# A change to a kernel

A Trainium2 kernel in raw Bass. Each change is traced through the code before it is run; then its result is given, and at the end why.

## The inputs

From the reference program:

~~~python
kernel_name = 'mk_conv_preact_d2_conv_nhwc128_f325e6'
~~~

The reference program's inputs, by name, type and shape:

~~~text
x: float32 [8, 32, 128, 128]
L0_conv_weight_real: float32 [32, 32, 128, 65]
L0_conv_weight_imag: float32 [32, 32, 128, 65]
L1_conv_norm1_w: float32 [1]
L1_conv_norm1_b: float32 [1]
L1_conv_Kcw: float32 [1, 32, 32, 17, 2]
L1_conv_Ksw: float32 [32, 1]
L1_conv_Qcw: float32 [1, 32, 32, 17, 2]
L1_conv_Qsw: float32 [32, 1]
L1_conv_Vcw: float32 [1, 32, 32, 17, 2]
L1_conv_Vsw: float32 [32, 1]
L1_conv_Pcw: float32 [32, 1, 64, 33, 2]
L1_conv_Psw: float32 [1, 32]
L1_conv_attn_w: float32 [1]
L1_conv_attn_b: float32 [1]
L1_conv_norm2_w: float32 [1]
L1_conv_norm2_b: float32 [1]
L1_conv_m0cw: float32 [1, 1, 64, 33, 2]
L1_conv_m0sw: float32 [1, 1]
L1_conv_m1cw: float32 [1, 1, 64, 33, 2]
L1_conv_m1sw: float32 [1, 1]
L1_conv_mon_w: float32 [1]
L1_conv_mon_b: float32 [1]
~~~

## The kernel

This version passes the check below. Parts that the changes do not touch are left out, as marked.

~~~python
from contextlib import ExitStack
import numpy as np
import concourse.bass as bass
from concourse import mybir
F32 = mybir.dt.float32
ALU = mybir.AluOpType
ACT = mybir.ActivationFunctionType
AX = mybir.AxisListType
B, T, N = 8, 32, 128
NH = 32
P = 128
NIMG = B * T
# ... lines 13 to 16 left out
JT = 9
CH = B
# ... lines 19 to 21 left out
PIX = N * N
EPS = 1e-5
# ... lines 24 to 27 left out
ROW_HF = np.array([QUARTERS[g][k] for g in range(4) for c in range(2) for k in range(KQ)])
# ... lines 29 to 38 left out
def shape_constants():
# ... lines 40 to 70 left out
    cov0 = np.where(ROW_HF == 0, 0.0, 1.0)[:, None] * np.ones((1, P))
    energy0 = cov0 * np.where(ROW_HF == -32, 0.5, 1.0)[:, None]
# ... lines 73 to 94 left out
        ("twos", np.full((P, P), 2.0)), ("mask", np.tile(np.eye(KQ), (P // KQ, 1))),
# ... lines 96 to 152 left out
def done(s, steps, by=1):
    return by * steps + begins(s)
def build(nc, x, w_all, consts, cat, weights, wat, out):
# ... lines 156 to 175 left out
    def free_all(eng):
        for s in pending:
            eng.sem_inc(s, START[s.name])
# ... lines 179 to 192 left out
    with whole:
        def keep(name, cols):
            return whole.enter_context(nc.sbuf_tensor(name, [P, cols], F32))
        cst = keep("cst", consts.shape[1])
        def K(name, lo=0, hi=P):
            a, n = cat[name]
            return cst[lo:hi, a:a + n]
        ps = [whole.enter_context(nc.psum_tensor(f"bank{i}", [P, 512], F32)) for i in range(8)]
        small = keep("small", wat["q_r"][0])
        coef, g_r, g_i = keep("coef", 2 * MF * NH), keep("g_r", NH * JT), keep("g_i", NH * JT)
# ... lines 203 to 206 left out
        def SM(name):
            return W(name, small, 0)
        gn_scale = keep("gn_scale", B)
        gn_shift = keep("gn_shift", B)
        early = ExitStack()
        qk = early.enter_context(nc.sbuf_tensor("qk", [P, vp_base - qk_base], F32))
        def linker(eng, link):
            count = [0]
            def run(ins):
                count[0] += 1
                ins.then_inc(link, 1)
                eng.wait_ge(link, count[0])
# ... lines 219 to 224 stand in the diff
            link(nc.vector.tensor_tensor(tmp, tmp, v, ALU.mult))
            link(nc.vector.tensor_scalar(tmp, tmp, -0.5, 1.5, ALU.mult, ALU.add))
            link(nc.vector.tensor_tensor(r, r, tmp, ALU.mult))
        with ExitStack() as st:
            def sb(name, cols):
                return st.enter_context(nc.sbuf_tensor(name, [P, cols], F32))
# ... lines 231 to 239 left out
            cols, grp, tmp = sb("s0_cols", 16), sb("s0_grp", 16), sb("s0_tmp", 8)
            const_in, col_ps, tot_ps, tot_sb = sem("const_in"), sem("s0_col_ps"), sem("s0_tot_ps"), sem("s0_tot_sb")
            x_in, summed = sem("s0_x_in", 8), sem("s0_summed", 8, 1)
            squared = sem("s0_squared", 8)
            lk, lk_w, col_sb, grp_ps, var_ready, root_ready = (
                sem("s0_" + n) for n in ("link", "link_w", "col_sb", "grp_ps", "var_ready", "root_ready"))
            with nc.Block() as block:
# ... lines 247 to 261 left out
                def _(act):
# ... lines 263 to 267 left out
                    act.wait_ge(var_ready, 1)
                    nc.scalar.activation(gn_scale[:, :], grp[:, 8:16], ACT.Sqrt).then_inc(root_ready, 1)
                @block.vector
                def _(dve):
                    tt, ts, stt = nc.vector.tensor_tensor, nc.vector.tensor_scalar, nc.vector.scalar_tensor_tensor
                    link_w = linker(dve, lk_w)
                    v3 = lambda t: t.rearrange("p (f n) -> p f n", n=NH)
                    bc = lambda name: SM(name).unsqueeze(1).broadcast_to([P, MF, NH])
# ... lines 276 to 279 left out
                    for c, op in (("r", ALU.add), ("i", ALU.subtract)):
                        z = VP("v_" + c)[:, 0:NH]
                        link_w(tt(z, z, VP("vrev_" + c), op))
                        link_w(ts(z, z, 0.5, None, ALU.mult))
# ... lines 284 to 289 left out
                    link_w(ts(c4[:, :, 0], h_r, K("is_re"), None, ALU.mult))
# ... lines 291 to 294 left out
                    dve.wait_ge(tot_ps, 1)
                    link = linker(dve, lk)
                    dve.wait_ge(tot_ps, 1)
# ... lines 298 to 304 left out
                    mean, var = grp[:, 0:8], grp[:, 8:16]
# ... lines 306 to 311 left out
                def _(pe):
# ... lines 313 to 316 left out
                            last = nc.tensor.matmul(ps[0][32 * q:32 * q + 32, :], K("ones")[:, 0:32], t[:, 512 * (q % 2):512 * (q % 2) + 512],
                                                    start=start, stop=stop, tile_position=(0, 32 * q))
# ... lines 319 to 327 left out
                    pe.wait_ge(summed[7], done(summed, T // 8))
                    pe.sem_inc(tot_ps, 1)
# ... lines 330 to 333 left out
                            last = nc.tensor.matmul(ps[2 + q][:, k:k + 1], tot[rows, k * N:(k + 1) * N], K("ident")[rows, 32 * q:32 * q + 1],
                                                    start=True, stop=True, tile_position=(32 * q, 0))
# ... lines 336 to 339 left out
        with ExitStack() as st:
            def sb(name, cols):
                return st.enter_context(nc.sbuf_tensor(name, [P, cols], F32))
# ... lines 343 to 363 left out
            with nc.Block() as block:
                @block.sync
                def _(sp):
# ... lines 367 to 379 left out
                    for n in range(4):
                        sp.wait_ge(stored[n], done(stored, T // 4, 128))
                @block.gpsimd
                def _(pool):
                    free_all(pool)
                    with pool.Fori(0, T // 4) as i:
                        for n in range(4):
# ... lines 387 to 389 left out
                            pool.sem_inc(edge_begun, 1)
# ... lines 391 to 429 left out
                def _(act):
# ... lines 431 to 436 left out
                    def odd(i, u):
                        act.wait_ge(*prev2(edge, i, u, 4))
                        for h in range(2):
# ... lines 440 to 442 left out
                            nc.scalar.copy(turned[u][:, h, 1], ps[6 + h][:, 0:ND]).then_inc(odd_sb[h][u], 1)
# ... lines 444 to 490 left out
        with ExitStack() as st:
            def sb(name, cols):
                return st.enter_context(nc.sbuf_tensor(name, [P, cols], F32))
# ... lines 494 to 513 left out
            sym_r, sym_i, tmp = (sb("s2_" + n, NH * JT) for n in ("sym_r", "sym_i", "tmp"))
            def QK(name):
                return W(name, qk, qk_base)
            with nc.Block() as block:
                @block.sync
                def _(sp):
# ... lines 520 to 534 left out
                    with sp.Fori(1, STEPS // 2) as i:
                        for u in range(2):
                            for done in (made_act, made_dve):
                                sp.wait_ge(done[GROUPS - 1], 2 * i + u - 1)
# ... lines 539 to 541 left out
                def _(pool):
                    free_all(pool)
                    nc.gpsimd.memset(mov[:, :], 0.0).then_inc(cleared, 1)
                    with pool.Fori(0, STEPS // 2) as i:
                        for u in range(2):
# ... lines 547 to 552 left out
                            pool.sem_inc(res_free[u], 1)
# ... lines 554 to 567 left out
                def make(eng, copy, scale, f, done, i, u, g):
# ... lines 569 to 575 left out
                    scale(mv[p0 + 32:p0 + 64, :, f, 1, :, js], rv[u][p0:p0 + 32, :, :, js], -1.0).then_inc(done[g], 1)
                def group(g):
                    return ps[g][:, 0:32 * GJ].rearrange("p (j f a b) -> p f a b j", f=2, a=2, b=B)
                def copy_plus(i, u, g):
# ... lines 580 to 582 left out
                    nc.scalar.copy(plus[g][:, :].rearrange("p (a b j) -> p a b j", a=2, b=B), group(g)[:, 0]).then_inc(plus_sb[g], 1)
# ... lines 584 to 626 left out
                def _(dve):
                    link = linker(dve, lk)
                    tt, ts = nc.vector.tensor_tensor, nc.vector.tensor_scalar
# ... lines 630 to 656 left out
        with ExitStack() as st:
            def sb(name, cols):
                return st.enter_context(nc.sbuf_tensor(name, [P, cols], F32))
# ... lines 660 to 666 left out
            grp, tmp = sb("s3_grp", 512), sb("s3_tmp", 256)
# ... lines 668 to 670 left out
            zeroed, tot_ps, lk, var_ready, root_ready = (sem("s3_" + n) for n in ("zeroed", "tot_ps", "link", "var_ready", "root_ready"))
            with nc.Block() as block:
# ... lines 673 to 692 left out
                def _(pe):
# ... lines 694 to 716 left out
                    for h in range(2):
                        pe.wait_ge(added[h][0], done(added[h], T // 2))
                        pe.wait_ge(added[h][1], done(added[h], T // 2))
                    pe.wait_ge(summed, done(summed, T))
                    pe.wait_ge(sqsummed, done(sqsummed, T))
                    for k in range(2):
                        nc.tensor.matmul(ps[4 + k][:, :], K("ones"), acc[:, k * 512:(k + 1) * 512], start=True, stop=True)
                        last = nc.tensor.matmul(ps[6 + k][:, :], K("ones"), acq[:, k * 512:(k + 1) * 512], start=True, stop=True)
                    last.then_inc(tot_ps, 1)
                @block.scalar
                def _(act):
                    def halves(i, u):
                        for h in range(2):
                            act.wait_ge(*now(col_ps[h], i, u))
                            act.wait_ge(*prev2(row_ps[h], i, u))
                            nc.scalar.copy(half[u][h][:, :], ps[2 * u + h][:, :]).then_inc(col_sb[h][u], 1)
# ... lines 733 to 745 left out
                    for u in range(2):
                        act.wait_ge(stored[u], done(stored, T // 2, 16))
                    act.wait_ge(var_ready, 1)
                    nc.scalar.activation(gn2_scale[:, :], grp[:, 256:512], ACT.Sqrt).then_inc(root_ready, 1)
                @block.vector
                def _(dve):
# ... lines 752 to 770 left out
                    dve.wait_ge(tot_ps, 1)
# ... lines 772 to 776 left out
                    mean, var = grp[:, 0:256], grp[:, 256:512]
# ... lines 778 to 787 left out
        img_sum, img_sumsq = keep("img_sum", NIMG), keep("img_sumsq", NIMG)
# ... lines 789 to 795 left out
        def images(tile, i, u, lo=0, hi=B):
# ... lines 797 to 814 left out
        def copy_rows(eng, copy, scale, i, u, h, rf, row_ps, row_sb, col_ps):
# ... lines 816 to 822 left out
            copy(turned[:, :, :, 1, :], v[:, :, :, 0, :]).then_inc(row_sb[h], 1)
        with ExitStack() as st:
            def sb(name, cols):
                return st.enter_context(nc.sbuf_tensor(name, [P, cols], F32))
# ... lines 827 to 921 left out
        with ExitStack() as st:
            def sb(name, cols):
                return st.enter_context(nc.sbuf_tensor(name, [P, cols], F32))
            mean, ex2, r, r_tmp = (sb("s5_" + n, 2) for n in ("mean", "ex2", "r", "r_tmp"))
# ... lines 926 to 934 left out
            stat_ps, var_ready, root_ready, lk, lkp, padded, r_spread, r_ps = (
# ... lines 936 to 951 left out
            with nc.Block() as block:
# ... lines 953 to 957 left out
                def _(pe):
# ... lines 959 to 966 left out
                    nc.tensor.matmul(ps[0][:, 0:NIMG], K("ones"), r_diag[:, :], start=True, stop=True).then_inc(r_ps, 1)
# ... lines 968 to 1002 left out
                def _(act):
                    nc.scalar.copy(LU3[0:64, :, :], U3[0:64, 0:17:2, :]).then_inc(packed, 1)
                    act.wait_ge(var_ready, 1)
                    nc.scalar.activation(r[:, :], ex2[:, :], ACT.Sqrt).then_inc(root_ready, 1)
                    nc.scalar.copy(LU3[64:128, 0:8, :], U3[0:64, 1:17:2, :]).then_inc(packed, 1)
# ... lines 1008 to 1028 left out
                def _(pool):
# ... lines 1030 to 1037 left out
                    pool.sem_inc(padded, 1)
                @block.vector
                def _(dve):
                    link = linker(dve, lk)
                    tt, ts = nc.vector.tensor_tensor, nc.vector.tensor_scalar
                    link(nc.vector.memset(img_sum[:, :], 0.0))
                    nc.vector.tensor_scalar_mul(img_sum[0:1, :], spec_u[0:1, 0:NIMG], float(PIX)).then_inc(means_in, 1)
# ... lines 1045 to 1051 left out
                    for gb in range(2):
                        ts(r_diag[:, gb * P:(gb + 1) * P], K("ident"), r[:, gb:gb + 1], None, ALU.mult).then_inc(r_spread, 1)
                    dve.wait_ge(sym_ps, 1)
                    ts(O3[:, MF - 1, :], ps[2][:, 0:NIMG], 1.0 / 128, None, ALU.mult).then_inc(weighted, 1)
# ... lines 1056 to 1063 left out
                    dve.sem_inc(low_ready, 1)
# ... lines 1065 to 1092 left out
                    dve.wait_ge(taken, done(taken, TU))
# ... lines 1094 to 1103 left out
                    dve.sem_inc(shifted, 1)
# ... lines 1105 to 1109 left out
                    dve.sem_inc(turned_probs, 1)
# ... lines 1111 to 1128 left out
                    dve.sem_inc(mix_ready, 1)
# ... lines 1130 to 1133 left out
                        link(nc.vector.scalar_tensor_tensor(m, m, r[:, gb:gb + 1], K("ident"), ALU.mult, ALU.add))
        turned.close()
        end_stage()
        with ExitStack() as st:
            def sb(name, cols):
                return st.enter_context(nc.sbuf_tensor(name, [P, cols], F32))
# ... lines 1140 to 1148 left out
            col = [sb(f"s6_col{g}", P) for g in range(2)]
# ... lines 1150 to 1170 left out
            with nc.Block() as block:
                @block.gpsimd
                def _(pool):
# ... lines 1174 to 1188 left out
                    with pool.Fori(1, MF) as f:
                        for g in range(2):
# ... lines 1191 to 1193 left out
                            pool.sem_inc(prepared, 1)
                            prepare(f, g)
                @block.tensor
                def _(pe):
                    def apply_h(i, u, g, pair):
# ... lines 1199 to 1202 left out
                        pe.sem_inc(pair_begun, 1)
# ... lines 1204 to 1228 left out
                    def turn_back(i, u, g):
                        pe.wait_ge(*this(flat_sb[g], i, u))
                        pe.wait_ge(spec_sb[1 - g], i + g + begins(spec_sb))
                        nc.tensor.matmul(ps[7][:, g * P:(g + 1) * P], flat[g][:, :], K("ident"), start=True, stop=True).then_inc(turned_ps[g], 1)
# ... lines 1233 to 1260 left out
                def _(act):
                    def copy_flat(i, u, g):
                        act.wait_ge(*this(out_ps[g], i, u))
                        act.wait_ge(*so_far(turned_ps[g], i, u))
                        nc.scalar.copy(flat[g][:, :], ps[6][:, g * P:(g + 1) * P]).then_inc(flat_sb[g], 1)
                    def copy_spec(i, u, g):
                        act.wait_ge(*this(turned_ps[g], i, u))
                        nc.scalar.copy(spec_o[:, bass.ds((U * i + u) * NIMG + g * P, P)], ps[7][:, g * P:(g + 1) * P]).then_inc(spec_sb[g], 1)
# ... lines 1269 to 1289 left out
        conv_var = keep("conv_var", NIMG)
        conv = spec_u
        with ExitStack() as st:
            def sb(name, cols):
                return st.enter_context(nc.sbuf_tensor(name, [P, cols], F32))
# ... lines 1295 to 1300 left out
            g_in, t_ps, t_sb, y_ps, y_sb, j_ps, pr_sb, c_sb, sq_sb, e_ps = (
                sem("s8_" + n, 2, s) for n, s in (("g_in", 0), ("t_ps", 1), ("t_sb", 1), ("y_ps", 1), ("y_sb", 1), ("j_ps", 1),
# ... lines 1303 to 1307 left out
            with nc.Block() as block:
# ... lines 1309 to 1320 left out
                def _(pe):
# ... lines 1322 to 1325 left out
                            last = nc.tensor.matmul(ps[u][:, g * P:(g + 1) * P], gs[u][:, g * P:(g + 1) * P], K("ident"),
                                                    start=True, stop=True)
                        last.then_inc(t_ps[u], 1)
                    def mix(i, u):
# ... lines 1330 to 1334 left out
                        last.then_inc(y_ps[u], 1)
# ... lines 1336 to 1339 left out
                    def energy(i, u, first=False):
                        pe.wait_ge(*now(sq_sb, i, u))
                        nc.tensor.matmul(E, K("twos"), sq[u][:, :], start=first, stop=False).then_inc(e_ps[u], 1)
# ... lines 1343 to 1362 left out
                        last = nc.tensor.matmul(ps[7][0:1, NIMG + g * P:NIMG + (g + 1) * P], mix_const[:, g:g + 1], K("ident"),
                                                start=True, stop=True)
# ... lines 1365 to 1369 left out
                    nc.tensor.matmul(E, K("energy0"), sq[0][:, :], start=False, stop=True).then_inc(e0_ps, 1)
                @block.scalar
                def _(act):
                    def copy_turned(i, u):
                        act.wait_ge(*now(t_ps, i, u))
                        act.wait_ge(*prev2(y_ps, i, u))
                        nc.scalar.copy(gt[u][:, :], ps[u][:, 0:NIMG]).then_inc(t_sb[u], 1)
# ... lines 1377 to 1394 left out
                def _(dve):
# ... lines 1396 to 1398 left out
                    def total(i, u, f, attention):
                        dve.wait_ge(*now(y_ps, i, u))
# ... lines 1401 to 1403 left out
                        nc.vector.tensor_scalar(pr[u][:, :], ys[u][:, :], SM("m0_r")[:, f], None, ALU.mult).then_inc(pr_sb[u], 1)
# ... lines 1405 to 1423 left out
                    nc.vector.memset(img_sum[:, :], 0.0).then_inc(sum_sb, 1)
                    dve.wait_ge(sum_sb, 1)
                    nc.vector.tensor_tensor(img_sum[0:1, :], ps[7][0:1, NIMG:2 * NIMG], ys[0][0:1, :], ALU.add).then_inc(sum_sb, 1)
# ... lines 1427 to 1449 left out
        def copy_half(i, u, h, half, bank, inv_ps, half_sb, out_ps):
# ... lines 1451 to 1453 left out
            nc.scalar.copy(half[:, :], bank[:, :]).then_inc(half_sb[h][u], 1)
        with ExitStack() as st:
            def sb(name, cols):
                return st.enter_context(nc.sbuf_tensor(name, [P, cols], F32))
# ... lines 1458 to 1464 left out
            by_image = half[:, :].rearrange("p (y n) -> p n y", n=P)
            PAIRS = P // CH // 2
            chunk_ready, zeroed = sem("s9_chunk_ready", 2), sem("s9_zeroed")
            inv_ps, half_sb, y_ps, y_sb = ([sem(f"s9_{n}{h}_", 2, 1) for h in range(2)] for n in ("inv_ps", "half_sb", "y_ps", "y_sb"))
# ... lines 1469 to 1472 left out
            with nc.Block() as block:
                @block.sync
                def _(sp):
# ... lines 1476 to 1483 left out
                    for u in range(2):
                        sp.wait_ge(stored[u], done(stored, 2 * PAIRS, 64))
# ... lines 1486 to 1499 left out
                def _(pe):
# ... lines 1501 to 1504 left out
                    def pixels(g, i, k, u):
                        pe.wait_ge(*now(g_in, i, u, 16))
                        for h in range(2):
# ... lines 1508 to 1513 left out
                            last.then_inc(y_ps[h][u], 1)
# ... lines 1515 to 1523 left out
                def halves(eng, copy, i, k, u, h):
                    eng.wait_ge(*now(inv_ps[h], i, u))
                    copy(by_image[:, bass.ds(8 * k + 4 * h, 4), :], ps[2 * u + h][:, :].rearrange("p (n y) -> p n y", n=4)).then_inc(half_sb[h][u], 1)
                @block.scalar
                def _(act):
                    def out_pixels(g, i, k, u, more):
                        act.wait_ge(*now(y_ps[0], i, u))
                        act.wait_ge(*prev2(stored, i, u, 64))
                        nc.scalar.activation(y[u][:, 0:512], ps[4 + 2 * u][:, :], ACT.Identity, bias=mix_const[:, g:g + 1]).then_inc(y_sb[0][u], 1)
                        if more:
                            act.wait_ge(*now(y_ps[1], i, u))
# ... lines 1535 to 1539 left out
                    for g in range(2):
# ... lines 1541 to 1544 left out
                        with act.Fori(0, PAIRS) as i:
                            for u in range(2):
                                halves(act, nc.scalar.copy, i + PAIRS * g, 2 * i + u, u, 0)
# ... lines 1548 to 1553 left out
                def _(dve):
                    for g in range(2):
                        if g:
                            for u in range(2):
                                dve.wait_ge(y_ps[1][u], PAIRS + 1)
                                dve.sem_inc(group_done, 1)
# ... lines 1560 to 1562 left out
                        with dve.Fori(0, PAIRS) as i:
                            for u in range(2):
                                n = i + PAIRS * g
                                dve.wait_ge(*now(y_ps[1], n, u))
# ... lines 1567 to 1569 left out
                                nc.vector.tensor_reduce(sums[:, bass.ds(2 * i + u + 16 * g, 1)], sq, AX.X, ALU.add).then_inc(reduced, 1)
                    dve.wait_ge(reduced, done(reduced, 4 * PAIRS))
                    nc.vector.tensor_reduce(total[:, :], sums[:, :].rearrange("p (g k) -> p g k", g=2), AX.X, ALU.add).then_inc(reduced, 1)
                    dve.wait_ge(reduced, done(reduced, 4 * PAIRS + 1))
# ... lines 1574 to 1582 stand in the diff
        conv1_3 = conv1[:, :].rearrange("p (n f) -> p n f", f=MF)
        def conv1_of(i, u, lo=0, hi=B):
            return conv1[:, :].rearrange("p (b t f) -> p t b f", b=B, t=T)[:, bass.ds(2 * i + u, 1), lo:hi, :].rearrange("p o b f -> p (o b) f")
# ... lines 1586 to 1592 left out
        with ExitStack() as st:
            def sb(name, cols):
                return st.enter_context(nc.sbuf_tensor("s10_" + name, [P, cols], F32))
            def lsem(n, k=None, starts=0):
                return sem("s10_" + n, k, starts)
# ... lines 1598 to 1606 left out
            y_in, chunk_scaled, chunk_ready = lsem("y_in", 2), lsem("chunk_scaled", 2), lsem("chunk_ready", 2)
            inv_ps, half_sb, out_ps, taken, v_ready = ([lsem(f"{n}{h}_", 2, s) for h in range(2)] for n, s in (
                ("inv_ps", 1), ("half_sb", 0), ("out_ps", 1), ("taken", 1), ("v_ready", 0)))
            row_ps, col_ps = ([lsem(f"{n}{h}_", 2, s) for h in range(2)] for n, s in (("row_ps", 0), ("col_ps", 1)))
            spec_done = lsem("spec_done", 2, 1)
            multiplied, energy_ready = lsem("multiplied", 2), lsem("energy_ready", 2)
            conv_ready, summed = lsem("conv_ready", 2), lsem("summed", 2, 1)
            crossed, y_scaled, scales_ready = lsem("crossed", 2), lsem("y_scaled", 2, 1), lsem("scales_ready")
            chunk_begun, scale_begun, conv_begun, energy_begun = (lsem(n) for n in ("chunk_begun", "scale_begun", "conv_begun", "energy_begun"))
            row_sb = lsem("row_sb", 2, 1)
# ... lines 1617 to 1622 stand in the diff
                def _(sp):
                    with sp.Fori(0, NT) as i:
                        for u in range(2):
                            sp.wait_ge(*prev2(taken[1], i, u))
                            sp.dma_start(yin[u][:, :], laid_channel(y_d, 2 * i + u)).then_inc(y_in[u], 16)
                @block.gpsimd
                def _(pool):
                    free_all(pool)
# ... lines 1631 to 1637 stand in the diff
                        nc.gpsimd.tensor_tensor(ch3[u][:, 0:MF, :].rearrange("p f n -> p n f"), images(conv[:, :], i, u),
                                                per_image(conv_scale[:, :], i, u).unsqueeze(2).broadcast_to([P, CH, MF]), ALU.mult
                                                ).then_inc(chunk_scaled[u], 1)
                        pool.wait_ge(*now(chunk_scaled, i, u))
                        nc.gpsimd.tensor_copy(ch3[u][0:1, 0, :], per_image(const[0:1, :], i, u)).then_inc(chunk_ready[u], 1)
                    def scale_y(i, u):
                        pool.wait_ge(*now(y_in, i, u, 16))
                        pool.sem_inc(scale_begun, 1)
                        by_image = yin[u][:, :].rearrange("y (n w) -> y n w", n=CH)
                        nc.gpsimd.tensor_tensor(by_image, by_image, per_image(y_scale[:, :], i, u).unsqueeze(2).broadcast_to([P, CH, N]),
                                                ALU.mult).then_inc(y_scaled[u], 1)
                    def filtered(i, u):
# ... lines 1650 to 1652 left out
                        pool.sem_inc(conv_begun, 1)
# ... lines 1654 to 1656 left out
                        pool.sem_inc(energy_begun, 1)
# ... lines 1658 to 1664 left out
                            filtered(i, u)
                            scale_y(i + 1, u)
                    for u in range(2):
# ... lines 1668 to 1675 stand in the diff
                                         prev(taken[h], i, u), inv_ps)
                    def inv_cols(i, u):
                        for h in range(2):
# ... lines 1679 to 1699 left out
                    turn(NT - 1, True)
                @block.scalar
                def _(act):
# ... lines 1703 to 1708 stand in the diff
                    def gelu(i, u):
                        for h in range(2):
                            act.wait_ge(*now(taken[h], i, u))
                            w = slice(512 * h, 512 * h + 512)
# ... lines 1713 to 1716 left out
                    def turn(i, last):
                        for u in range(2):
# ... lines 1719 to 1721 left out
                            copy_rows(act, nc.scalar.copy, nc.scalar.mul, i, u, 1, rf[u], row_ps, row_sb, col_ps)
# ... lines 1723 to 1731 left out
                    for u in range(2):
                        act.wait_ge(m_stored[u], done(m_stored, NT, 16))
                @block.vector
                def _(dve):
# ... lines 1736 to 1764 stand in the diff
                        for h in range(2):
                            dve.wait_ge(*now(out_ps[h], i, u))
                            w = slice(512 * h, 512 * h + 512)
                            tt(v[u][:, w], ps[6 + h][:, :], yin[u][:, w], ALU.add).then_inc(taken[h][u], 1)
                    def spectrum(i, u):
                        for h in range(2):
                            dve.wait_ge(*now(col_ps[h], i, u))
                            four = slice(4 * h * MF, (4 * h + 4) * MF)
# ... lines 1773 to 1777 left out
                            ts(per_image(img_sum[0:1, :], i, u, 4 * h, 4 * h + 4), x[0:1, 0, :, 0], float(PIX), None, ALU.mult)
                        last.then_inc(multiplied[u], 1)
                    def correlate(i, u):
                        pd = prod[u][:, :].rearrange("p (a n f) -> p a n f", a=2, f=MF)
                        dve.wait_ge(*now(conv_ready, i, u))
                        for h in range(2):
                            x = ps[4 + h][:, 0:8 * MF].rearrange("r (n a f) -> r a n f", n=4, a=2)
                            tt(pd[:, 1, 4 * h:4 * h + 4], conv1_of(i, u, 4 * h, 4 * h + 4), x[:, 0], ALU.mult).then_inc(crossed[u], 1)
                            dve.sem_inc(spec_done[h], 1)
                    def sums(i, u):
                        dve.wait_ge(*now(squared, i, u))
                        nc.vector.tensor_reduce(per_image(img_sumsq[:, :], i, u), sq[:, :].rearrange("y (n w) -> y n w", n=CH), AX.X,
                                                ALU.add).then_inc(reduced, 1)
                    def spectrum_sums(i, u):
# ... lines 1792 to 1794 left out
                        nc.vector.tensor_reduce(images(esum[:, :], i, u).rearrange("p n a -> p a n"), pd[:, :, :, 1:MF], AX.X, ALU.add)
                        nc.vector.tensor_copy(per_image(cross0[:, :], i, u), pd[:, 1, :, 0]).then_inc(summed[u], 1)
# ... lines 1797 to 1806 left out
                    link(nc.vector.memset(img_sum[:, :], 0.0))
# ... lines 1808 to 1812 left out
        with ExitStack() as st:
            def sb(name, cols):
                return st.enter_context(nc.sbuf_tensor("s11_" + name, [P, cols], F32))
            def lsem(n, k=None, starts=0):
                return sem("s11_" + n, k, starts)
            names = ("x", "m", "y")
            tin = {n: [sb(f"{n}{k}", CW) for k in range(4)] for n in names}
            res = [sb(f"res{u}", CW) for u in range(2)]
            half = [[sb(f"half{u}{h}", 512) for h in range(2)] for u in range(2)]
# ... lines 1822 to 1828 stand in the diff
            chunk_scaled, chunk_ready = lsem("chunk_scaled", 2), lsem("chunk_ready", 2)
            inv_ps, half_sb, out_ps, taken = ([lsem(f"{n}{h}_", 2, 1) for h in range(2)] for n in ("inv_ps", "half_sb", "out_ps", "taken"))
            herm_ps, herm_sb, tot_ps, var_ready, root_ready, lk, zeroed, const_ready = (
                lsem(n) for n in ("herm_ps", "herm_sb", "tot_ps", "var_ready", "root_ready", "link", "zeroed", "const_ready"))
            chunk_begun = lsem("chunk_begun")
            src = {"m": m_d, "y": y_d, "x": x1_d}
            with nc.Block() as block:
# ... lines 1836 to 1846 left out
                @block.gpsimd
                def _(pool):
                    free_all(pool)
# ... lines 1850 to 1856 stand in the diff
                        nc.gpsimd.tensor_tensor(ch3[u][:, :, 0:MF], conv1_of(i, u),
                                                per_image(conv_scale[:, :], i, u).unsqueeze(2).broadcast_to([P, CH, MF]), ALU.mult
                                                ).then_inc(chunk_scaled[u], 1)
                        pool.wait_ge(*now(chunk_scaled, i, u))
                        nc.gpsimd.tensor_copy(ch3[u][0:1, :, 0], per_image(const[0:1, :], i, u)).then_inc(chunk_ready[u], 1)
                    prepare(0, 0)
                    prepare(0, 1)
                    with pool.Fori(1, NT) as i:
                        for u in range(2):
                            prepare(i, u)
# ... lines 1867 to 1879 stand in the diff
                                         prev2(half_sb[h], i, u), inv_ps)
                    def turn(i, last):
                        for u in range(2):
# ... lines 1883 to 1891 left out
                def _(act):
                    act.wait_ge(herm_ps, 1)
                    nc.scalar.activation(herm_sq[:, :], ps[2][:, 0:NIMG], ACT.Square).then_inc(herm_sb, 1)
# ... lines 1895 to 1900 stand in the diff
                    def scale_y(i, n):
                        act.wait_ge(t_in["y"][n], 16 * (i + 1))
                        for b in range(CH):
                            w = slice(b * N, (b + 1) * N)
                            last = nc.scalar.activation(tin["y"][n][:, w], tin["y"][n][:, w], ACT.Copy,
                                                        scale=a_scale[:, bass.ds(4 * i + n + T * b, 1)])
# ... lines 1907 to 1920 left out
                    for u in range(2):
                        act.wait_ge(stored[u], done(stored, NT, 16))
                @block.vector
                def _(dve):
# ... lines 1925 to 1953 stand in the diff
                            dve.wait_ge(*now(y_scaled, i2, u))
                            dve.wait_ge(*prev2(stored, i2, u, 16))
                            for h in range(2):
                                dve.wait_ge(*now(out_ps[h], i2, u))
                                w = slice(512 * h, 512 * h + 512)
                                tt(res[u][:, w], ps[4 + 2 * u + h][:, :], tin["y"][n][:, w], ALU.add).then_inc(y_added[h][u], 1)
                                dve.sem_inc(taken[h][u], 1)
# ... lines 1961 to 1963 left out
                            for b in range(CH):
                                w = slice(b * N, (b + 1) * N)
                                last = stt(res[u][:, w], tin["m"][n][:, w], m_scale[:, bass.ds(4 * i + n + T * b, 1)], res[u][:, w],
# ... lines 1967 to 1987 left out
~~~

## The check

Each version is built for the chip and then run in the instruction-level simulator with its race detector on. The run must end, and the outputs must be finite and agree with the reference within bounds. A version can fail by a data race, a semaphore race, a deadlock, NaN or inf, wrong values, a read of memory that it has not written, or a refusal by the build. The simulator fills memory that was never written with NaN and refuses most reads of bytes that still belong to an earlier tile. The race detector takes semaphore waits and drains, with what follows from them, as order. Queue order serves between TensorE's matmuls and transposes, except in the row-tile case below; on another engine it does not order a compute instruction's write after an earlier compute instruction's read, whatever the distance. It also counts as data races, when nothing orders them, two engines on one PSUM bank and 32-partition quadrant, reads included; two matmuls from different row tiles of one tiling mode into one bank and quadrant; and two Pool instructions in which different Q7 cores both read or both write the same 16 partitions, the cores being counted from each operand's start partition. A wait on an engine's compute instruction covers its earlier compute instructions. Most reads of SBUF or PSUM bytes last written under another tensor's name are refused, padding included.

## Change 1, to the kernel above

~~~diff
--- before.py
+++ after.py
@@ -219,6 +219,8 @@
             return run
         def inv_std(dve, link, v, r, tmp, var_ready, root_ready, n):
             nc.vector.tensor_scalar(v, v, 0.0, EPS, ALU.max, ALU.add).then_inc(var_ready, 1)
+            refined_root(dve, link, v, r, tmp, root_ready, n)
+        def refined_root(dve, link, v, r, tmp, root_ready, n):
             dve.wait_ge(root_ready, n)
             link(nc.vector.reciprocal(r, r))
             link(nc.vector.tensor_tensor(tmp, r, r, ALU.mult))
@@ -1574,9 +1576,21 @@
                     for g in range(2):
                         nc.vector.tensor_scalar(img_sumsq[:, g * P:(g + 1) * P], K("ident"), total[:, g:g + 1], None, ALU.mult)
         end_stage()
-        alpha, a_scale, a_shift, conv_scale, const, y_scale = (
-            keep(n, NIMG) for n in ("alpha", "a_scale", "a_shift", "conv_scale", "const", "y_scale"))
-        mean, var, root, tmp, tmp2 = (keep("img_" + n, NIMG) for n in ("mean", "var", "root", "tmp", "tmp2"))
+        a_scale, conv_scale, const, y_scale = (keep(n, NIMG) for n in ("a_scale", "conv_scale", "const", "y_scale"))
+        alpha, a_col, a_shift, c_col, const_col, y_col, mean, var, root, tmp, tmp2, conv_tot = (keep("img_" + n, 2) for n in (
+            "alpha", "a_col", "a_shift", "c_col", "const_col", "y_col", "mean", "var", "root", "tmp", "tmp2", "conv_tot"))
+        spread = [keep(f"spread{k}", NIMG) for k in range(3)]
+        def on_diagonal(k, col, done):
+            for g in range(2):
+                nc.vector.tensor_scalar(spread[k][:, g * P:(g + 1) * P], K("ident"), col[:, g:g + 1], None, ALU.mult).then_inc(done, 1)
+        def by_image(out, tile, ones, start=True, stop=True):
+            for g in range(2):
+                last = nc.tensor.matmul(out[:, g:g + 1], tile[:, g * P:(g + 1) * P], ones, start=start, stop=stop)
+            return last
+        def as_row(out, col):
+            for g in range(2):
+                last = nc.tensor.matmul(out[0:1, g * P:(g + 1) * P], col[:, g:g + 1], K("ident"), start=True, stop=True)
+            return last
         esum = keep("esum", 2 * NIMG)
         cross0 = keep("cross0", NIMG)
         conv1 = spec_o
@@ -1617,6 +1631,8 @@
             squared, reduced, zeroed = lsem("squared"), lsem("reduced", None, 1), lsem("zeroed")
             m_stored = lsem("m_stored", 2, 16)
             tot_ps, var_ready, root_ready, lk = (lsem(n) for n in ("tot_ps", "var_ready", "root_ready", "link"))
+            a_spread, y_spread, conv_spread, row_known = (lsem(n) for n in ("a_spread", "y_spread", "conv_spread", "row_known"))
+            a_ps, y_ps, const_ps, conv_ps = (lsem(n) for n in ("a_ps", "y_ps", "const_ps", "conv_ps"))
             MR, MI = SM("m1_r"), SM("m1_i")
             with nc.Block() as block:
                 @block.sync
@@ -1631,7 +1647,7 @@
                     for t in chunk:
                         nc.gpsimd.memset(t[:, :], 0.0).then_inc(zeroed, 1)
                     pool.wait_ge(zeroed, 2)
-                    pool.wait_ge(scales_ready, 1)
+                    pool.wait_ge(scales_ready, 3)
                     def prepare(i, u):
                         pool.wait_ge(*prev2(inv_ps[1], i, u))
                         pool.sem_inc(chunk_begun, 1)
@@ -1668,8 +1684,17 @@
                         filtered(NT - 1, u)
                 @block.tensor
                 def _(pe):
-                    nc.tensor.matmul(ps[0][:, 0:NIMG], K("ones"), img_sum[:, :], start=True, stop=True)
-                    nc.tensor.matmul(ps[0][:, NIMG:2 * NIMG], K("ones"), img_sumsq[:, :], start=True, stop=True).then_inc(tot_ps, 1)
+                    by_image(ps[0][:, 0:2], img_sum, K("ones")[:, 0:1])
+                    by_image(ps[0][:, 2:4], img_sumsq, K("ones")[:, 0:1])
+                    by_image(ps[0][:, 4:6], conv_var, K("ident")[:, 0:1]).then_inc(tot_ps, 1)
+                    pe.wait_ge(a_spread, 2)
+                    nc.tensor.matmul(ps[1][:, 0:NIMG], K("ones"), spread[0][:, :], start=True, stop=True).then_inc(a_ps, 1)
+                    pe.wait_ge(y_spread, 2)
+                    nc.tensor.matmul(ps[1][:, NIMG:2 * NIMG], K("ones"), spread[1][:, :], start=True, stop=True).then_inc(y_ps, 1)
+                    pe.wait_ge(row_known, 1)
+                    as_row(ps[3][:, NIMG:2 * NIMG], const_col).then_inc(const_ps, 1)
+                    pe.wait_ge(conv_spread, 2)
+                    nc.tensor.matmul(ps[3][:, 0:NIMG], K("ones"), spread[2][:, :], start=True, stop=True).then_inc(conv_ps, 1)
                     def inv_rows(i, u):
                         for h in range(2):
                             inverse_rows(pe, i, u, h, lambda n: ch3[u][:, :, n], now(chunk_ready, i, u), ps[6 + h],
@@ -1703,6 +1728,12 @@
                     for n, t in enumerate((var, tmp2, tmp2)):
                         act.wait_ge(var_ready, n + 1)
                         nc.scalar.activation(root[:, :], t[:, :], ACT.Sqrt).then_inc(root_ready, 1)
+                    act.wait_ge(y_ps, 1)
+                    nc.scalar.copy(y_scale[:, :], ps[1][:, NIMG:2 * NIMG]).then_inc(scales_ready, 1)
+                    act.wait_ge(const_ps, 1)
+                    nc.scalar.copy(const[0:1, :], ps[3][0:1, NIMG:2 * NIMG]).then_inc(scales_ready, 1)
+                    act.wait_ge(a_ps, 1)
+                    nc.scalar.copy(a_scale[:, :], ps[1][:, 0:NIMG])
                     def halves(i, u):
                         for h in range(2):
                             copy_half(i, u, h, half[u][h], ps[6 + h], inv_ps, half_sb, out_ps)
@@ -1736,29 +1767,35 @@
                     tt, ts, stt = nc.vector.tensor_tensor, nc.vector.tensor_scalar, nc.vector.scalar_tensor_tensor
                     link = linker(dve, lk)
                     dve.wait_ge(tot_ps, 1)
-                    link(ts(mean[:, :], ps[0][:, 0:NIMG], 1.0 / PIX, None, ALU.mult))
-                    link(ts(var[:, :], ps[0][:, NIMG:2 * NIMG], 1.0 / PIX, None, ALU.mult))
+                    link(ts(mean[:, :], ps[0][:, 0:2], 1.0 / PIX, None, ALU.mult))
+                    link(ts(var[:, :], ps[0][:, 2:4], 1.0 / PIX, None, ALU.mult))
+                    link(nc.vector.tensor_copy(conv_tot[:, :], ps[0][:, 4:6]))
                     link(tt(tmp[:, :], mean[:, :], mean[:, :], ALU.mult))
                     link(tt(var[:, :], var[:, :], tmp[:, :], ALU.subtract))
                     inv_std(dve, link, var[:, :], root[:, :], tmp[:, :], var_ready, root_ready, 1)
-                    link(ts(a_scale[:, :], root[:, :], SM("attn_w"), None, ALU.mult))
-                    link(tt(a_shift[:, :], mean[:, :], a_scale[:, :], ALU.mult))
+                    link(ts(a_col[:, :], root[:, :], SM("attn_w"), None, ALU.mult))
+                    on_diagonal(0, a_col, a_spread)
+                    link(tt(a_shift[:, :], mean[:, :], a_col[:, :], ALU.mult))
                     link(ts(a_shift[:, :], a_shift[:, :], -1.0, SM("attn_b"), ALU.mult, ALU.add))
                     link(ts(var[:, :], var[:, :], -EPS, None, ALU.add))
-                    link(tt(tmp2[:, :], a_scale[:, :], a_scale[:, :], ALU.mult))
+                    link(tt(tmp2[:, :], a_col[:, :], a_col[:, :], ALU.mult))
                     link(tt(tmp2[:, :], tmp2[:, :], var[:, :], ALU.mult))
                     inv_std(dve, link, tmp2[:, :], root[:, :], tmp[:, :], var_ready, root_ready, 2)
-                    link(tt(alpha[:, :], a_scale[:, :], root[:, :], ALU.mult))
+                    link(tt(alpha[:, :], a_col[:, :], root[:, :], ALU.mult))
                     link(ts(alpha[:, :], alpha[:, :], SM("norm2_w"), None, ALU.mult))
-                    link(tt(const[:, :], mean[:, :], alpha[:, :], ALU.mult))
-                    link(ts(const[:, :], const[:, :], -1.0, SM("norm2_b"), ALU.mult, ALU.add))
-                    link(ts(const[:, :], const[:, :], SM("m0sw"), None, ALU.mult))
-                    link(ts(y_scale[:, :], alpha[:, :], SM("m0sw"), None, ALU.mult))
+                    link(ts(y_col[:, :], alpha[:, :], SM("m0sw"), None, ALU.mult))
                     link(tt(tmp2[:, :], alpha[:, :], alpha[:, :], ALU.mult))
-                    link(tt(tmp2[:, :], tmp2[:, :], conv_var[:, :], ALU.mult))
-                    inv_std(dve, link, tmp2[:, :], root[:, :], tmp[:, :], var_ready, root_ready, 3)
-                    link(tt(conv_scale[:, :], alpha[:, :], root[:, :], ALU.mult))
-                    dve.sem_inc(scales_ready, 1)
+                    link(tt(tmp2[:, :], tmp2[:, :], conv_tot[:, :], ALU.mult))
+                    nc.vector.tensor_scalar(tmp2[:, :], tmp2[:, :], 0.0, EPS, ALU.max, ALU.add).then_inc(var_ready, 1)
+                    on_diagonal(1, y_col, y_spread)
+                    link(tt(const_col[:, :], mean[:, :], alpha[:, :], ALU.mult))
+                    link(ts(const_col[:, :], const_col[:, :], -1.0, SM("norm2_b"), ALU.mult, ALU.add))
+                    ts(const_col[:, :], const_col[:, :], SM("m0sw"), None, ALU.mult).then_inc(row_known, 1)
+                    refined_root(dve, link, tmp2[:, :], root[:, :], tmp[:, :], root_ready, 3)
+                    link(tt(c_col[:, :], alpha[:, :], root[:, :], ALU.mult))
+                    on_diagonal(2, c_col, conv_spread)
+                    dve.wait_ge(conv_ps, 1)
+                    nc.vector.tensor_copy(conv_scale[:, :], ps[3][:, 0:NIMG]).then_inc(scales_ready, 1)
                     def layer_input(i, u):
                         dve.wait_ge(*now(y_scaled, i, u))
                         dve.wait_ge(*prev2(m_stored, i, u, 16))
@@ -1822,7 +1859,10 @@
             chunk = [sb(f"chunk{u}", 64 * CH) for u in range(2)]
             ch3 = [c[:, :].rearrange("p (n f) -> p n f", f=64) for c in chunk]
             herm_sq = sb("herm_sq", NIMG)
-            m_scale, energy, cov = (sb(n, NIMG) for n in ("m_scale", "energy", "cov"))
+            m_scale = sb("m_scale", NIMG)
+            energy, cov, m_col = (sb(n, 2) for n in ("energy", "cov", "m_col"))
+            m_spread, conv_spread, row_known, m_ps, conv_ps, const_ps = (
+                lsem(n) for n in ("m_spread", "conv_spread", "row_known", "m_ps", "conv_ps", "const_ps"))
             t_in = {n: lsem(f"{n}_in", 4) for n in names}
             stored, finished = lsem("stored", 2, 16), lsem("finished", 2, 1)
             y_scaled, y_added, m_added = lsem("y_scaled", 2), [lsem(f"y_added{h}_", 2) for h in range(2)], lsem("m_added", 2)
@@ -1850,7 +1890,7 @@
                     for t in chunk:
                         nc.gpsimd.memset(t[:, :], 0.0).then_inc(zeroed, 1)
                     pool.wait_ge(zeroed, 2)
-                    pool.wait_ge(const_ready, 1)
+                    pool.wait_ge(const_ready, 3)
                     def prepare(i, u):
                         pool.wait_ge(*prev2(inv_ps[1], i, u))
                         pool.sem_inc(chunk_begun, 1)
@@ -1867,13 +1907,23 @@
                 @block.tensor
                 def _(pe):
                     nc.tensor.matmul(ps[2][:, 0:NIMG], K("herm"), conv1_3[:, :, 0], start=True, stop=True).then_inc(herm_ps, 1)
-                    nc.tensor.matmul(ps[0][:, 0:NIMG], K("ones"), img_sum[:, :], start=True, stop=True)
-                    nc.tensor.matmul(ps[0][:, NIMG:2 * NIMG], K("ones"), img_sumsq[:, :], start=True, stop=True)
-                    nc.tensor.matmul(ps[3][:, 0:NIMG], K("twos"), esum[:, NIMG:2 * NIMG], start=True, stop=False)
-                    nc.tensor.matmul(ps[3][:, 0:NIMG], K("cov0"), cross0[:, :], start=False, stop=True)
-                    nc.tensor.matmul(ps[1][:, 0:NIMG], K("twos"), esum[:, 0:NIMG], start=True, stop=False)
+                    by_image(ps[0][:, 0:2], img_sum, K("ones")[:, 0:1])
+                    by_image(ps[0][:, 2:4], img_sumsq, K("ones")[:, 0:1])
+                    def two_sums(out, first, first_row, second, second_row):
+                        for g in range(2):
+                            images = slice(g * P, (g + 1) * P)
+                            nc.tensor.matmul(out[:, g:g + 1], first[:, images], first_row, start=True, stop=False)
+                            last = nc.tensor.matmul(out[:, g:g + 1], second[:, images], second_row, start=False, stop=True)
+                        return last
+                    two_sums(ps[3], esum[:, NIMG:2 * NIMG], K("twos")[:, 0:1], cross0, K("cov0")[:, 0:1])
                     pe.wait_ge(herm_sb, 1)
-                    nc.tensor.matmul(ps[1][:, 0:NIMG], K("energy0"), herm_sq[:, :], start=False, stop=True).then_inc(tot_ps, 1)
+                    two_sums(ps[1], esum[:, 0:NIMG], K("twos")[:, 0:1], herm_sq, K("energy0")[:, 0:1]).then_inc(tot_ps, 1)
+                    pe.wait_ge(m_spread, 2)
+                    nc.tensor.matmul(ps[4][:, 0:NIMG], K("ones"), spread[0][:, :], start=True, stop=True).then_inc(m_ps, 1)
+                    pe.wait_ge(conv_spread, 2)
+                    nc.tensor.matmul(ps[4][:, NIMG:2 * NIMG], K("ones"), spread[1][:, :], start=True, stop=True).then_inc(conv_ps, 1)
+                    pe.wait_ge(row_known, 1)
+                    as_row(ps[5], const_col).then_inc(const_ps, 1)
                     def rows(i, u):
                         for h in range(2):
                             inverse_rows(pe, i, u, h, lambda n: ch3[u][:, n, :], now(chunk_ready, i, u), ps[2 * u + h],
@@ -1895,6 +1945,10 @@
                     for n in range(2):
                         act.wait_ge(var_ready, n + 1)
                         nc.scalar.activation(root[:, :], var[:, :], ACT.Sqrt).then_inc(root_ready, 1)
+                    act.wait_ge(m_ps, 1)
+                    nc.scalar.copy(m_scale[:, :], ps[4][:, 0:NIMG]).then_inc(const_ready, 1)
+                    act.wait_ge(const_ps, 1)
+                    nc.scalar.copy(const[0:1, :], ps[5][0:1, 0:NIMG]).then_inc(const_ready, 1)
                     def halves(i, u):
                         for h in range(2):
                             copy_half(i, u, h, half[u][h], ps[2 * u + h], inv_ps, half_sb, out_ps)
@@ -1925,29 +1979,33 @@
                     tt, ts, stt = nc.vector.tensor_tensor, nc.vector.tensor_scalar, nc.vector.scalar_tensor_tensor
                     link = linker(dve, lk)
                     dve.wait_ge(tot_ps, 1)
-                    link(nc.vector.tensor_copy(energy[:, :], ps[1][:, 0:NIMG]))
-                    link(nc.vector.tensor_copy(cov[:, :], ps[3][:, 0:NIMG]))
+                    link(nc.vector.tensor_copy(energy[:, :], ps[1][:, 0:2]))
+                    link(nc.vector.tensor_copy(cov[:, :], ps[3][:, 0:2]))
                     link(nc.vector.tensor_copy(var[:, :], energy[:, :]))
                     inv_std(dve, link, var[:, :], root[:, :], tmp[:, :], var_ready, root_ready, 1)
-                    link(nc.vector.tensor_copy(conv_scale[:, :], root[:, :]))
-                    link(ts(mean[:, :], ps[0][:, 0:NIMG], 1.0 / PIX, None, ALU.mult))
-                    link(ts(var[:, :], ps[0][:, NIMG:2 * NIMG], 1.0 / PIX, None, ALU.mult))
+                    link(nc.vector.tensor_copy(c_col[:, :], root[:, :]))
+                    link(ts(mean[:, :], ps[0][:, 0:2], 1.0 / PIX, None, ALU.mult))
+                    link(ts(var[:, :], ps[0][:, 2:4], 1.0 / PIX, None, ALU.mult))
                     link(tt(tmp[:, :], mean[:, :], mean[:, :], ALU.mult))
                     link(tt(var[:, :], var[:, :], tmp[:, :], ALU.subtract))
-                    link(tt(cov[:, :], cov[:, :], conv_scale[:, :], ALU.mult))
+                    link(tt(cov[:, :], cov[:, :], c_col[:, :], ALU.mult))
                     link(ts(cov[:, :], cov[:, :], 2.0, None, ALU.mult))
                     link(stt(var[:, :], var[:, :], SM("m1sw"), cov[:, :], ALU.mult, ALU.add))
-                    link(tt(energy[:, :], energy[:, :], conv_scale[:, :], ALU.mult))
-                    link(tt(energy[:, :], energy[:, :], conv_scale[:, :], ALU.mult))
+                    link(tt(energy[:, :], energy[:, :], c_col[:, :], ALU.mult))
+                    link(tt(energy[:, :], energy[:, :], c_col[:, :], ALU.mult))
                     link(stt(var[:, :], var[:, :], SM("m1sw"), energy[:, :], ALU.mult, ALU.add))
                     inv_std(dve, link, var[:, :], root[:, :], tmp[:, :], var_ready, root_ready, 2)
                     link(ts(root[:, :], root[:, :], SM("mon_w"), None, ALU.mult))
-                    link(tt(conv_scale[:, :], conv_scale[:, :], root[:, :], ALU.mult))
-                    link(ts(m_scale[:, :], root[:, :], SM("m1sw"), None, ALU.mult))
-                    link(tt(tmp[:, :], mean[:, :], m_scale[:, :], ALU.mult))
+                    link(ts(m_col[:, :], root[:, :], SM("m1sw"), None, ALU.mult))
+                    on_diagonal(0, m_col, m_spread)
+                    link(tt(c_col[:, :], c_col[:, :], root[:, :], ALU.mult))
+                    on_diagonal(1, c_col, conv_spread)
+                    link(tt(tmp[:, :], mean[:, :], m_col[:, :], ALU.mult))
                     link(tt(tmp[:, :], a_shift[:, :], tmp[:, :], ALU.subtract))
-                    link(ts(const[:, :], tmp[:, :], SM("mon_b"), None, ALU.add))
-                    dve.sem_inc(const_ready, 1)
+                    ts(const_col[:, :], tmp[:, :], SM("mon_b"), None, ALU.add).then_inc(row_known, 1)
+                    dve.wait_ge(conv_ps, 1)
+                    nc.vector.tensor_copy(conv_scale[:, :], ps[4][:, NIMG:2 * NIMG]).then_inc(const_ready, 1)
+                    dve.wait_ge(const_ready, 3)
                     with dve.Fori(0, T // 4) as i:
                         for n in range(4):
                             u, i2 = n % 2, 2 * i + n // 2
~~~

### Trace

1. The hunks in order.
   - `inv_std` is split and `refined_root` holds its tail.
   - `keep` tiles: the per-image vectors become [P,2] columns, except `a_scale`, `conv_scale`, `const` and `y_scale`; three `spread` tiles [P,256] and the helpers `on_diagonal`, `by_image`, `as_row` are added.
   - s10 semaphores: `a_spread`, `y_spread`, `conv_spread`, `row_known`, `a_ps`, `y_ps`, `const_ps`, `conv_ps`.
   - s10 pool: `scales_ready` waits for 3 instead of 1.
   - s10 tensor: sums go to ps[0] columns 0 to 5, broadcasts to ps[1] and ps[3].
   - s10 scalar: three copies out of ps[1] and ps[3].
   - s10 vector: the chain on columns, then a copy from ps[3] to `conv_scale`.
   - s11 tiles and semaphores: `m_spread`, `conv_spread`, `row_known`, `m_ps`, `conv_ps`, `const_ps`.
   - s11 pool: `const_ready` waits for 3.
   - s11 tensor: ps[0], ps[1], ps[3] columns, then ps[4] and ps[5].
   - s11 scalar: copies from ps[4] and ps[5].
   - s11 vector: the chain on columns, then a copy from ps[4].

2. The split `inv_std`. The increment of `var_ready` precedes the wait on `root_ready`, as before. For the third root the `tensor_scalar` on `tmp2` is written out with the same `.then_inc(var_ready, 1)`, and `refined_root(..., 3)` comes later. ACT waits `var_ready` 1, 2, 3 and increments `root_ready` three times. The counts agree.

3. Helpers. `by_image` uses a [128,128] stationary tile and a [128,1] moving column, giving out [128,1]: image n of group g lands on partition n. `as_row` uses a [128,1] stationary column and the identity, giving a [1,128] row. `on_diagonal` scales the identity by a per-partition column; ones times it spreads each value over all 128 partitions. Shapes and values agree. GpSimd touches none of these banks. The name `by_image` inside `scale_y` is a local of that function, so it does not disturb the helper.

4. s10, ps[0]: could several `start=True` groups in one bank destroy sums? The Trainium skill's PSUM page says `first_mm` clears bits and not data, and each group here is a single matmul that overwrites its own column. Columns 0 to 5 survive. DVE reads only after `tot_ps`, which the last matmul increments. `conv_var` row selection by `K("ident")[:, 0:1]` needs finite values on all rows; its writer is left out, but the removed line multiplied all of its rows.

5. s10, ps[1]. PE writes columns 0:256 after `a_spread` 2 and columns 256:512 after `y_spread` 2. ACT first waits `y_ps` 1, so both matmuls have completed before its first read; its second read needs `a_ps`, already met. Does PE write ps[1] while ACT reads? The printed prologue has no later PE write to ps[1]. Closed for the prologue.

6. s10, ps[3]. PE:
   `pe.wait_ge(row_known, 1)`; `as_row(ps[3][:, NIMG:2 * NIMG], const_col).then_inc(const_ps, 1)`; `pe.wait_ge(conv_spread, 2)`; matmul into `ps[3][:, 0:NIMG]`, incrementing `conv_ps`.
   ACT: after its third root, `act.wait_ge(y_ps, 1)`, copy, `act.wait_ge(const_ps, 1)`, then `nc.scalar.copy(const[0:1, :], ps[3][0:1, NIMG:2 * NIMG])`.
   DVE: after `row_known`, `refined_root` waits `root_ready` 3, then `c_col`, `on_diagonal(2, c_col, conv_spread)`, `dve.wait_ge(conv_ps, 1)`, and a copy from ps[3].
   Question: does anything put the ACT read of ps[3] before the PE write at `conv_spread`?

7. Backwards from that PE write: it needs `conv_spread` 2, from DVE, which needs `root_ready` 3, which ACT gives with its third Sqrt. In ACT program order the ps[3] copy comes after that Sqrt, behind the `y_scale` copy. So the PE write knows only ACT work up to the third Sqrt. Forwards from the ACT copy: its increment is `scales_ready`, which only Pool awaits in the printed lines, with 3. Neither PE nor DVE waits on it here. The read and the write are unordered.

8. Do they meet in one bank and quadrant? `ps[3]` is one [P,512] F32 tensor, 2 KiB a partition, hence one bank. ACT reads partition 0, quadrant 0. The PE matmul writes all 128 partitions, quadrant 0 included. Columns 256:512 against 0:256 do not separate them: the PSUM page says a different address in the same bank and quadrant still collides. The DVE read of `ps[3][:, 0:NIMG]` after `conv_ps` is likewise unordered with the ACT read, and reads against reads count.

9. s11, ps[4]. PE writes 0:256, increments `m_ps`, waits `conv_spread` 2, writes 256:512. ACT copies `ps[4][:, 0:NIMG]` after `m_ps`. `conv_spread` comes from DVE after `c_col`, right after the `m_spread` diagonals; DVE awaits nothing from ACT between. Again the ACT read over all four quadrants is unordered with the PE write and with the DVE copy. In s11, ps[5] is written once and read by ACT alone in the prologue; that part is quiet.

10. Remaining places. `scales_ready`: two ACT increments and one DVE increment make 3, and Pool waits for all. `const_ready`: the same count of 3, and DVE's own wait for 3 follows its increment. No cycle: ACT needs `y_ps` and `const_ps`, which need DVE work done before `refined_root`, and that needs only ACT's Sqrt. `spread[0]` and `spread[1]` are reused in s11 after the stage end. `two_sums` opens and closes each column's group before the next start, so no partial sum is cleared. `a_shift`, `conv_scale` and `const` keep writers before their readers. Tiles shrink on balance, so space is not pressed.

11. Forecast: the values and counts hold, but in s10 the ACT copy of `const` from ps[3] and the PE matmul for `conv_scale` into the same bank have no order, and the detector would report it whatever the timing. The s11 pair on ps[4] would follow. A data race of the PSUM bank kind is expected first.

Verdict before the run: it fails with a data race (chance of passing: 4 in 100).

### Result

The version failed with a data race.

~~~text
PsumBankConflict: PSUM bank conflict (core 0): Activation READ(bank3) and the earlier PE WRITE(bank3) both use PSUM bank 3, partitions 0-31, and nothing orders them: the earlier instruction is PE instruction #17660 and engine Activation is only synchronized with PE instructions through #17659.
Prior Instruction I-7538 :  PE Matmult wait:S[s10_conv_spread]>=2 out=[dt.float32@bank3_set:[[512, 128], [1, 256]]] in=[dt.float32@spread2_set:[[256, 128], [1, 256]], dt.float32@cst_set+1426:[[2480, 128], [1, 128]]] start_tensor_calc=True stop_tensor_calc=True tile_size=(128, 128) tile_position=(0, 0)  update:S[s10_conv_ps]++1
Current Instruction I-8009 : ACT TensorCopy wait:S[s10_const_ps]>=1 out=[dt.float32@const_set:[[256, 1], [1, 256]]] in=[dt.float32@bank3_set+256:[[512, 1], [1, 256]]]  update:S[s10_scales_ready]++1
~~~

## Trying a fix

Steps 6 to 8 found it: Activation's bank 3 read, I-8009, needs only s10_const_ps, which ends at PE instruction #17659; the s10_conv_spread matmul, I-7538, is #17660. Step 9 is its s11 twin on ps[4]. Each needs one bank per reader.

~~~diff
--- before.py
+++ after.py
@@ -1693,5 +1693,5 @@
                     nc.tensor.matmul(ps[1][:, NIMG:2 * NIMG], K("ones"), spread[1][:, :], start=True, stop=True).then_inc(y_ps, 1)
                     pe.wait_ge(row_known, 1)
-                    as_row(ps[3][:, NIMG:2 * NIMG], const_col).then_inc(const_ps, 1)
+                    as_row(ps[2], const_col).then_inc(const_ps, 1)
                     pe.wait_ge(conv_spread, 2)
                     nc.tensor.matmul(ps[3][:, 0:NIMG], K("ones"), spread[2][:, :], start=True, stop=True).then_inc(conv_ps, 1)
@@ -1732,5 +1732,5 @@
                     nc.scalar.copy(y_scale[:, :], ps[1][:, NIMG:2 * NIMG]).then_inc(scales_ready, 1)
                     act.wait_ge(const_ps, 1)
-                    nc.scalar.copy(const[0:1, :], ps[3][0:1, NIMG:2 * NIMG]).then_inc(scales_ready, 1)
+                    nc.scalar.copy(const[0:1, :], ps[2][0:1, 0:NIMG]).then_inc(scales_ready, 1)
                     act.wait_ge(a_ps, 1)
                     nc.scalar.copy(a_scale[:, :], ps[1][:, 0:NIMG])
@@ -1922,5 +1922,5 @@
                     nc.tensor.matmul(ps[4][:, 0:NIMG], K("ones"), spread[0][:, :], start=True, stop=True).then_inc(m_ps, 1)
                     pe.wait_ge(conv_spread, 2)
-                    nc.tensor.matmul(ps[4][:, NIMG:2 * NIMG], K("ones"), spread[1][:, :], start=True, stop=True).then_inc(conv_ps, 1)
+                    nc.tensor.matmul(ps[6][:, 0:NIMG], K("ones"), spread[1][:, :], start=True, stop=True).then_inc(conv_ps, 1)
                     pe.wait_ge(row_known, 1)
                     as_row(ps[5], const_col).then_inc(const_ps, 1)
@@ -2005,5 +2005,5 @@
                     ts(const_col[:, :], tmp[:, :], SM("mon_b"), None, ALU.add).then_inc(row_known, 1)
                     dve.wait_ge(conv_ps, 1)
-                    nc.vector.tensor_copy(conv_scale[:, :], ps[4][:, NIMG:2 * NIMG]).then_inc(const_ready, 1)
+                    nc.vector.tensor_copy(conv_scale[:, :], ps[6][:, 0:NIMG]).then_inc(const_ready, 1)
                     dve.wait_ge(const_ready, 3)
                     with dve.Fori(0, T // 4) as i:
~~~

In s10 ACT alone reads ps[2] and DVE alone reads ps[3]; in s11 ACT reads ps[4] and DVE ps[6]. Each matmul finishes before its reader's wait, and no semaphore count or allocation changes. Later PE reuse is likely held by `chunk_ready`, since Pool first awaits all three increments of `scales_ready` or `const_ready`. The remaining risk is left-out loop code that touches ps[2] or ps[6] sooner, or a hidden second fault; a pass is likely. Chance of passing: 86 in 100.

The patched version passed the check.

The run confirms that the patched version has no bank conflict left that the check reports; it was not run on a chip. The patch cures both pairs and adds no wait. "Each needs one bank per reader" is too strong: a PE wait on ACT's copy, with DVE's read ordered too, would also serve. It gives up sharing banks 3 and 4. The ps[4] hunk was not tested alone. That later PE reuse of ps[2] and ps[6] waits for these reads, called likely, rests on left-out lines.

## Why change 1 failed

The deciding rule, on the Trainium skill's PSUM page, is bank × quadrant, not address: two engines there need an order, whatever their columns. Before the change DVE alone read ps[0] in the printed s10 prologue, after `tot_ps`, which the last printed prologue matmul increments.

On a chip (not run) the PSUM page says overlapping accesses raise `PSUM_COLLISION`, with wrong data for readers, so harm depends on timing.

The trace in hindsight. Steps 6 to 8 decided it, and their counts hold: `root_ready` 3, `conv_spread` 2, `scales_ready` 3.

Step 9's second fault was not reached by the failing run, which stopped at bank 3. The patched version does not have it: that matmul and the DVE copy use `ps[6]`.

Step 10's "reused in s11 after the stage end" rests on left-out lines, and step 4's doubt about `conv_var` on a left-out writer. The passing run used both unchanged, which settles them for the simulator only.

To carry over. When a change packs several small results into one PSUM bank, check for each reader that every access to that bank and quadrant by another engine, a read included, is ordered before the read or after it; disjoint columns and a semaphore on the matmul whose result is read do not order a later write or another engine's read.
